# A change to a kernel

A Trainium2 kernel in raw Bass. Each change is traced through the code before it is run; then its result is given, and at the end why.

## The inputs

From the reference program:

~~~python
kernel_name = 'mk_adj_preln_d1_adj_r2_e80e70'
~~~

The reference program's inputs, by name, type and shape:

~~~text
x: float32 [2048, 256]
adj: int32 [2048, 2048]
nodemask: int32 [2048]
L0_gnn_h_target: float32 [2048, 256]
L0_gnn_ln1_scale: float32 [256]
L0_gnn_ln1_bias: float32 [256]
L0_gnn_Wq: float32 [256, 256]
L0_gnn_bq: float32 [256]
L0_gnn_Wk: float32 [256, 256]
L0_gnn_bk: float32 [256]
L0_gnn_Wv: float32 [256, 256]
L0_gnn_bv: float32 [256]
L0_gnn_Wo: float32 [256, 256]
L0_gnn_bo: float32 [256]
L0_gnn_ln2_scale: float32 [256]
L0_gnn_ln2_bias: float32 [256]
L0_gnn_W1: float32 [256, 1024]
L0_gnn_W2: float32 [1024, 256]
~~~

## The kernel

This version passes the check below. Parts that the changes do not touch are left out, as marked.

~~~python
from contextlib import ExitStack
import concourse.bass as bass
from concourse import mybir
ALU = mybir.AluOpType
ACT = mybir.ActivationFunctionType
AX = mybir.AxisListType
F32 = mybir.dt.float32
F32R = mybir.dt.float32r
I32 = mybir.dt.int32
P = 128
N = 2048
D = 256
H = 8
HD = D // H
F = 4 * D
EPS = 1e-5
NEG = 1e30
HUGE = 3e38
QSCALE = -float(HD) ** -0.5
NB = N // P
DC = D // P
FC = F // P
GT = 512
GB = GT // P
NG = N // GT
HG = P // HD
PAIR = 2 * P
NPAIR = N // PAIR
CH = 1024
UCH = 2 * N // CH
PCH = UCH * H
PAIRS_IN_BODY = 2
BCH = PAIRS_IN_BODY * PCH
BU = PAIRS_IN_BODY * H
TRIPS = NPAIR // PAIRS_IN_BODY
ROWS = UCH // 2
FULLS = 8
HALF = P // 2
TURNS = FULLS // 2
TBLOCKS = NB * ROWS // TURNS
VECTOR_FULLS = (0, 3, 4)
SCALAR_FULLS = (1, 2, 5, 6, 7)
PV_LAG = 2
SUM_LAG = PV_LAG + HG
DEN_STEP = 3
TURN_STEP = 5
PR = 4
PLACE = (0, 1, 3, 2)
MR = 16
CR = HG + 1
FR = 4
POOL_LOW = (1, 3)
VECTOR_LOW = tuple(f for f in range(FC) if f not in POOL_LOW)
def program(nc, x, adj, nodemask, h_target, ln1_scale, ln1_bias, Wq, bq, Wk, bk, Wv, bv, Wo, bo,
            ln2_scale, ln2_bias, W1, W2, out):
    with ExitStack() as ctx:
        def sb(name, shape, dt=F32):
            return ctx.enter_context(nc.sbuf_tensor(name, shape, dt))
        def sem(name):
            return ctx.enter_context(nc.semaphore(name))
        parts_scr = nc.dram_tensor("parts_scr", (2, D, N), F32).ap()
        bias_scr = nc.dram_tensor("bias_scr", (D,), F32).ap()
        ctx_scr = nc.dram_tensor("ctx_scr", (D, N), F32).ap()
        rden_scr = nc.dram_tensor("rden_scr", (NB, H, P), F32).ap()
        kst = sb("kst", [P, H, N], F32R)
        qst = sb("qst", [P, 2, H, PAIR], F32R)
        vals = sb("vals", [P, NB, D])
        prob = sb("prob", [P, PR, N])
        probT = sb("probT", [P, 2, NB, PAIR])
        mask = sb("mask", [P, 2, 2, N])
        cpart = sb("cpart", [P, CR, PAIR])
        csum = sb("csum", [P, PAIR])
        cin0 = sb("cin0", [P, DC, GT])
        cin1 = sb("cin1", [P, DC, GT])
        cin2 = sb("cin2", [P, DC, GT])
        htin = sb("htin", [P, GB, D])
        s1_row = sb("s1_row", [P, D])
        mv_t = sb("mv_t", [P, 2 * NG, GB, 2])
        rstd_t = sb("rstd_t", [P, 2 * NG, GB])
        wo = sb("wo", [P, DC, D])
        rows2 = sb("rows2", [P, 3, D])
        ident = sb("ident", [P, P])
        part_sel = sb("part_sel", [P, HD])
        minhalf = sb("minhalf", [P, MR])
        minrow = sb("minrow", [P, MR // 2])
        denrow = sb("denrow", [P, 2, 2, H])
        rden = sb("rden", [P, NB, H])
        rdenT = sb("rdenT", [2 * H, P])
        half_neg = sb("half_neg", [P, GB])
        nmask_i = wo[0:NB, 0, 0:P].bitcast(I32)
        nmask_r = wo[0:NB, 0, P:2 * P]
        bias_r = wo[0:5 * DC, 1, 0:P]
        bias_c = sb("bias_c", [P, 3 * DC])
        nmaskf = sb("nmaskf", [P, NB])
        kbias = sb("kbias", [P, DC])
        qbias_s = sb("qbias_s", [P, DC])
        stats = sb("stats", [P, GB, 6])
        mv = sb("mv", [P, 2, GB, 2])
        vareps = sb("vareps", [P, 2, GB])
        rstd = sb("rstd", [P, 2, GB])
        xs = [prob[:, 0:2, :].rearrange("p a (b d) -> p (a b) d", d=D), probT[:, 0, :, :]]
        turned_ring = prob[:, 2, :].rearrange("p (r c n) -> p r c n", r=2, c=DC)
        mask_i = prob[:, 3, :].bitcast(I32)
        spare = probT[:, 1, :, :].rearrange("p b t -> p (b t)")
        wqkv = spare[:, 0:3 * DC * D].rearrange("p (w c n) -> p w c n", w=3, c=DC)
        ofs = 3 * DC * D
        wo_early = spare[:, ofs:ofs + DC * D].rearrange("p (c n) -> p c n", c=DC)
        ofs += DC * D
        brow = spare[0:1, ofs:ofs + 3 * D].rearrange("p (r n) -> p r n", r=3)
        ofs += 3 * D
        small_f = spare[:, ofs:NB * PAIR]
        rest_bm = [htin[:, 0:2, :].rearrange("p b d -> p (b d)"), cin0[:, 0, :], cin0[:, 1, :],
                   cpart[:, 0:2, :].rearrange("p r t -> p (r t)")]
        bias_m = [[prob[:, 3, g * GT:(g + 1) * GT] for g in range(NG)], rest_bm]
        ring_hl = mask[:, 1, :, :].rearrange("p a n -> p (a n)").bitcast(F32R).rearrange(
            "p (r s n) -> p r s n", r=FR, s=2)
        kring = qst[:, :, :, :].rearrange("p b h t -> p (b h t)").rearrange("p (r s n) -> p r s n", r=FR, s=2)
        NS = 2 * NG
        stats_x = small_f[:, 0:6 * GB].rearrange("p (b s) -> p b s", s=6)
        stats_h = small_f[:, 6 * GB:12 * GB].rearrange("p (b s) -> p b s", s=6)
        ofs = 12 * GB
        mv_x = small_f[:, ofs:ofs + NS * GB * 2].rearrange("p (k b s) -> p k b s", k=NS, s=2)
        ofs += 2 * NS * GB
        eps_x, var_h, root_h, mean_r, nbias_h, nmean_x = (
            small_f[:, ofs + a * NS * GB:ofs + (a + 1) * NS * GB].rearrange("p (k b) -> p k b", k=NS)
            for a in range(6))
        mv_h, rstd_h = mv_t[:, :, :, :], rstd_t[:, :, :]
        w12 = mask[:, 0, :, :]
        k1 = kst[:, :, :].rearrange("p h n -> p (h n)")
        q1 = qst[:, :, :, :].rearrange("p b h t -> p b (h t)")
        w1h = q1[:, 0, :]
        w1l, w2h, w2l = (kst[:, h, :] for h in range(3))
        W1L_HEAD, W2H_HEAD, W2L_HEAD, HID_HEAD = range(4)
        NORM_PIECES = 2 * DC
        hidTh, hidTl = (k1[:, 3 * N + s * DC * GT:3 * N + (s + 1) * DC * GT].rearrange("p (c n) -> p c n", c=DC)
                        for s in range(2))
        gelh, gell = (k1[:, 4 * N + s * FC * GT:4 * N + (s + 1) * FC * GT].rearrange("p (c n) -> p c n", c=FC)
                      for s in range(2))
        rsps = [hid_place.bitcast(F32) for hid_place in (hidTh, hidTl, hidTh)]
        w1h_c, w1l_c = (w.rearrange("p (c f) -> p c f", c=DC) for w in (w1h, w1l))
        w2h_c, w2l_c = (w.rearrange("p (c d) -> p c d", c=FC) for w in (w2h, w2l))
        gel = prob[:, 0:2, :].rearrange("p a (c n) -> p (a c) n", n=GT)
        cin_rest = probT[:, :, :, :].rearrange("p b s t -> p (b s t)")[:, 0:DC * GT].rearrange(
            "p (c n) -> p c n", c=DC)
        cins = [cin0[:], cin1[:], cin2[:], cin_rest]
        rsps.append(probT[:, :, :, :].rearrange("p b s t -> p (b s t)")[:, DC * GT:2 * DC * GT].rearrange(
            "p (c n) -> p c n", c=DC))
        m1 = mask[:, 1, :, :].rearrange("p a n -> p (a n)")
        s2_bc, b2_bc, bo_bc = (rows2[:, k, :] for k in range(3))
        hid = m1[:, 1024:2048].rearrange("p (b d) -> p b d", d=D)
        xres = m1[:, 3072:4096].rearrange("p (b d) -> p b d", d=D)
        ht2 = vals[:, 0:2 * GB, :]
        score = [ctx.enter_context(nc.psum_tensor(f"score{i}", [P, CH], F32)) for i in range(2)]
        trA = ctx.enter_context(nc.psum_tensor("trA", [P, GT], F32))
        trB = ctx.enter_context(nc.psum_tensor("trB", [P, GT], F32))
        pv = ctx.enter_context(nc.psum_tensor("pv", [P, GT], F32))
        trC = ctx.enter_context(nc.psum_tensor("trC", [P, GT], F32))
        places = ((trA, trB), (pv, trC))
        bank = [score[0][:, 0:GT], score[0][:, GT:CH], score[1][:, 0:GT], score[1][:, GT:CH],
                trA[:, :], trB[:, :], pv[:, :], trC[:, :]]
        s_rows = sem("mask_and_biases_loaded")
        s_w1 = sem("ln1_scale_loaded")
        s_wq = sem("query_weights_loaded")
        s_wk = sem("key_weights_loaded")
        s_wv = sem("value_weights_loaded")
        s_wb = sem("bias_rows_loaded")
        s_wqs = sem("query_weights_scaled")
        s_mbi = sem("mask_spread_loaded")
        s_mb = sem("masked_bias_ready")
        s_neg = sem("mean_negated")
        s_ident = sem("identity_ready")
        s_brow = sem("bias_columns_loaded")
        s_browT = sem("bias_columns_turned")
        s_rowsf = sem("mask_as_float")
        s_rowsT = sem("mask_and_biases_turned")
        s_xin = [sem(f"group_loaded{g}") for g in range(2 * NG)]
        s_adj0 = sem("adj_loaded0")
        s_adj1 = sem("adj_loaded1")
        s_psel = sem("part_selector_ready")
        s_biases = sem("biases_copied")
        s_zero = sem("constants_zeroed")
        s_const = sem("constants_ready")
        s_stat = sem("stats_taken")
        s_mv1 = sem("moments_x")
        s_mv2 = sem("moments")
        s_pc = sem("pool_small_step")
        s_r2 = sem("rstd_ready")
        s_relu = sem("relu_done")
        s_xn = sem("normalised")
        s_cen = sem("target_centred_and_scaled")
        s_tp = sem("rows_transposed")
        s_tc = sem("transposes_shifted")
        s_prj = sem("projected")
        s_vp = sem("values_projected")
        s_hi = sem("high_part")
        s_lo = sem("low_part")
        s_ve = sem("values_copied")
        s_parts = [sem(f"parts_stored{r}") for r in range(FR + 2)]
        s_kst = [sem(f"keys_stacked{g}") for g in range(NG - 1)]
        s_klast = [sem(f"last_keys_stacked{hh}") for hh in range(HG)]
        s_own = sem("keys_copied_in_own_quadrant")
        s_bo = sem("value_bias_projected")
        s_bo1 = sem("output_bias_added")
        s_bo2 = sem("output_bias_ready")
        s_bst = sem("output_bias_stored")
        s_qst = [sem(f"queries_stacked{b}") for b in range(2)]
        s_q0 = sem("first_head_queries_stacked")
        s_htin = sem("targets_loaded")
        s_m0 = sem("first_mask_ready")
        s_m = sem("mask_ready")
        s_qk = sem("scores_ready")
        s_mx = sem("minimum_taken")
        s_nm = sem("minimum_of_row")
        s_exp = sem("exp_done")
        s_trD = sem("transposed_for_vector")
        s_trA = sem("transposed_for_scalar")
        s_evD = sem("copied_by_vector")
        s_evA = sem("copied_by_scalar")
        s_pv = sem("context_summed")
        s_ctx = sem("context_copied")
        s_sum = sem("parts_summed")
        s_sumc = sem("sums_copied")
        s_cst = [sem(f"context_stored{r}") for r in range(2)]
        s_den = sem("denominators")
        s_rt = sem("reciprocals_turned")
        s_rtc = sem("turned_reciprocals_copied")
        s_wol = sem("output_weights_loaded")
        s_w3 = sem("ln2_and_bias_loaded")
        s_w1l = sem("ffn_weights1_loaded")
        s_w2l = sem("ffn_weights2_loaded")
        s_w1s = sem("ffn_weights1_split")
        s_w2s = sem("ffn_weights2_split")
        s_cin = [sem(f"context_loaded{g}") for g in range(NG)]
        s_xr = sem("x_loaded")
        s_cn = sem("context_normalised")
        s_dst = sem("reciprocals_stored")
        s_rsp = [sem(f"reciprocals_spread{g}") for g in range(NG)]
        s_wo = sem("output_projected")
        s_h1 = sem("bias_added")
        s_h2 = sem("residual_added")
        s_st3 = sem("stats_taken3")
        s_mv3 = sem("moments3")
        s_p3 = sem("pool_small_step3")
        s_r3 = sem("rstd3_ready")
        s_n1 = sem("centred3")
        s_n2 = sem("ln2_affine")
        s_n3 = sem("ln2_masked")
        s_t3 = sem("ln2_transposed")
        s_c3 = sem("ln2_high_part")
        s_c3l = sem("ln2_low_part")
        s_f1 = sem("ffn1_done")
        s_g = sem("gelu_done")
        s_gl = sem("gelu_low_part_vector")
        s_glp = sem("gelu_low_part_pool")
        s_f2 = sem("ffn2_done")
        s_xh = sem("x_added")
        s_y1 = sem("ffn_added")
        s_out = sem("out_stored")
        def rows(a, g):
            return a.rearrange("(b p) d -> p b d", p=P)[:, g * GB:(g + 1) * GB, :]
        def wait(eng, s, value):
            if isinstance(value, int) and value <= 0:
                return
            eng.wait_ge(s, value)
        def turn_place(u, m):
            return places[(u + (1, 0, 0, 1)[m]) % 2]
        def product_place(u):
            return places[u % 2]
        def turned_bank(u, j):
            return turn_place(u, j // 2)[j % 2][:].rearrange("p (s t) -> p s t", t=HALF)
        def half_of_turned(u, j):
            c, m = divmod(j // 2, TURNS // ROWS)
            at = c * P + j % 2 * HALF
            return probT[:, u % 2, m * TBLOCKS:(m + 1) * TBLOCKS, at:at + HALF]
        def sum_at(v):
            return min(HG * (v + 1), NPAIR * H - 1)
        block = ctx.enter_context(nc.Block())
        STEPS = [("t", 0)] + [("s", g) for g in range(NG)] + [("t", g) for g in range(1, NG)]
        SOURCES = [k for k, (kind, _) in enumerate(STEPS) if kind == "s"]
        TARGETS = [k for k, (kind, _) in enumerate(STEPS) if kind == "t"]
        LAST_SOURCE = SOURCES[-1]
        def is_source(k):
            return STEPS[k][0] == "s"
        def sources_until(k):
            return sum(1 for j in SOURCES if j <= k)
        def targets_until(k):
            return k + 1 - sources_until(k)
        def tokens(k):
            return xs[k // NG][:, k % NG * GB:(k % NG + 1) * GB, :]
        def turned(k):
            return turned_ring[:, k % 2, :, :]
        def slice_of(k, c):
            return ((sources_until(k) if is_source(k) else targets_until(k)) - 1) * DC + c
        QUERY_SLOTS = (0, 1, 2, 3, 0, 1, 4, 5)
        def slot_of(k, c):
            return slice_of(k, c) % FR if is_source(k) else QUERY_SLOTS[slice_of(k, c)]
        def split_halves(k, c):
            r = slot_of(k, c)
            if r < FR:
                return (kring if is_source(k) else ring_hl)[:, r, :, :]
            return (cin1, cin2)[r - FR][:, :, :].bitcast(F32R)
        def stored_until(n):
            return [len([q for q in QUERY_SLOTS[:n] if q == r]) for r in range(FR + 2)]
        TURN_BANK = (0, 0, 0, 0, 0, 0, 4, 4)
        PROJECTION_BANK = (2, 6, 2, 6, 2, 6, 6, 6)
        def projection(k, m):
            return bank[PROJECTION_BANK[k] + m]
        def turn_bank(k, c):
            return bank[TURN_BANK[k] + c]
        QUADRANTS = (0, 0, 1, 1)
        KEY_QUADRANTS = (0, 1, 0, 1)
        def load_adj(sp, pair, s):
            b = 0 if s is s_adj0 else 1
            sp.dma_start(
                mask[:, b, :, :].bitcast(I32),
                adj[bass.ds(pair * PAIR, PAIR), :].rearrange("(b p) n -> p b n", p=P)).then_inc(s, 16)
        def load_queries(sp, pair, b, heads=slice(0, H), s=None):
            for quad in range(4):
                sp.dma_start(
                    qst[HD * quad:HD * (quad + 1), b, heads, :].bitcast(F32),
                    parts_scr[QUADRANTS[quad], :, bass.ds(pair * PAIR, PAIR)].rearrange(
                        "(h d) n -> d h n", d=HD)[:, heads, :]).then_inc(s_qst[b] if s is None else s, 16)
        @block.sync
        def _(sp):
            def load_rows(k):
                kind, g = STEPS[k]
                sp.dma_start(tokens(k), rows(x if kind == "s" else h_target, g)).then_inc(s_xin[k], 16)
            def load_weights(j, w, s):
                sp.dma_start(wqkv[:, j, :, :], w.rearrange("(c p) n -> p c n", p=P)).then_inc(s, 16)
# ... lines 330 to 348 left out
            def stack_quarter(k, hh, turn, s):
                g = STEPS[k][1]
                r = slice_of(k, 0) % FR
                quad = (hh + turn) % 4
                sp.dma_start(
                    kst[HD * quad:HD * (quad + 1), hh:H:HG, g * GT:(g + 1) * GT].bitcast(F32),
                    kring[HD * hh:HD * (hh + 1), r:r + DC, KEY_QUADRANTS[quad], :].bitcast(F32)
                ).then_inc(s, 16)
            def stack_keys(k):
                sp.wait_ge(s_lo, DC * (k + 1))
                for turn in range(1, 4):
                    for hh in range(HG):
                        stack_quarter(k, hh, turn, s_kst[STEPS[k][1]])
            def stack_last(hh):
                sp.wait_ge(s_lo, DC * (LAST_SOURCE + 1))
                for turn in range(1, 4):
                    stack_quarter(LAST_SOURCE, hh, turn, s_klast[hh])
            def store_queries(k):
                g = STEPS[k][1]
                for c in range(DC):
                    sp.wait_ge(s_lo, DC * k + c + 1)
                    sp.dma_start(
                        parts_scr[:, c * P:(c + 1) * P, g * GT:(g + 1) * GT].rearrange("s p n -> p s n"),
                        split_halves(k, c).bitcast(F32)).then_inc(s_parts[slot_of(k, c)], 16)
# ... lines 373 to 398 left out
            def store(i, v):
                p, c = v // DC, v % DC
                pair = i * PAIRS_IN_BODY + p
                sp.wait_ge(s_sumc, i * (BU // HG) + v + 1)
                sp.nop(nofuse=True)
                sp.dma_start(ctx_scr[c * P:(c + 1) * P, bass.ds(pair * PAIR, PAIR)],
                             csum[:]).then_inc(s_cst[v % 2], 16)
            def store_reciprocals(i, p):
                pair = i * PAIRS_IN_BODY + p
                sp.wait_ge(s_rtc, pair + 1)
                sp.nop(nofuse=True)
                sp.dma_start(rden_scr[bass.ds(pair * 2, 2), :, :].rearrange("b h q -> (b h) q"),
                             rdenT[:]).then_inc(s_dst, 16)
            def spread_reciprocals(g):
                sp.wait_ge(s_dst, 16 * (NPAIR // NG) * (g + 1))
                for h in range(H):
                    c, hh = h // HG, h % HG
                    sp.dma_start(
                        rsps[g][HD * hh:HD * (hh + 1), c, :].rearrange("p (b q) -> p b q", q=P),
                        rden_scr.rearrange("b h q -> h b q")[h:h + 1, g * GB:(g + 1) * GB, :].to_broadcast(
                            [HD, GB, P])).then_inc(s_rsp[g], 16)
            def refill(i, p):
                pair = i * PAIRS_IN_BODY + p
                sp.wait_ge(s_mx, pair * PCH + PCH)
                sp.nop(nofuse=True)
                load_adj(sp, pair + 2, (s_adj0, s_adj1)[p])
                sp.wait_ge(s_qk, pair * PCH + PCH)
                sp.nop(nofuse=True)
                load_queries(sp, pair + 2, p)
            def load_context(g):
                sp.dma_start(cins[g], ctx_scr[:, g * GT:(g + 1) * GT].rearrange("(c p) n -> p c n", p=P)
                             ).then_inc(s_cin[g], 16)
            def load_ahead():
                sp.wait_ge(s_mx, (NPAIR - 1) * PCH)
                for j, (w, s) in enumerate(((W1, s_w1l), (W2, s_w2l))):
                    sp.dma_start(w12[:, j, :].rearrange("p (c f) -> p c f", f=w.shape[1]),
                                 w.rearrange("(c p) f -> p c f", p=P)).then_inc(s, 16)
                sp.wait_ge(s_cst[0], 16 * (NPAIR - 1))
                sp.wait_ge(s_cst[1], 16 * (NPAIR - 2))
                for g in range(NG - 1):
                    load_context(g)
# ... lines 440 to 446 left out
            def body(i, first, last):
                for p in range(PAIRS_IN_BODY):
                    if not (first and p == 0):
                        store(i, DC * p - 1)
                    if not (first and p == 0):
                        store_reciprocals(i, p - 1)
                    store(i, DC * p)
                    if not last:
                        refill(i, p)
            body(0, True, False)
            with sp.Fori(1, TRIPS - 1) as i:
                body(i, False, False)
            i = TRIPS - 1
            store(i, -1)
            store_reciprocals(i, -1)
            store(i, 0)
            load_ahead()
            store(i, 1)
            sp.wait_ge(s_qk, (NPAIR - 1) * PCH + UCH * (HID_HEAD + 1))
            spread_reciprocals(0)
            spread_reciprocals(1)
# ... lines 468 to 471 left out
            def load_target(g):
                sp.wait_ge(s_h2, GB * g)
                sp.dma_start(htin[:], rows(h_target, g)).then_inc(s_htin, 16)
            sp.wait_ge(s_mx, NPAIR * PCH)
            sp.dma_start(xres, rows(x, 0)).then_inc(s_xr, 16)
            load_target(1)
            store(TRIPS, -1)
            store_reciprocals(TRIPS - 1, 1)
            for r in range(2):
                sp.wait_ge(s_cst[r], 16 * (NPAIR * DC // 2))
            load_context(NG - 1)
            spread_reciprocals(NG - 1)
# ... lines 484 to 497 left out
        def _(pool):
# ... lines 499 to 506 left out
            PIECES = 16
            step = [0]
            def small(ins):
                step[0] += 1
                ins.then_inc(s_pc, 1)
                pool.wait_ge(s_pc, step[0])
# ... lines 513 to 527 left out
            def convert(b, k, s, count):
                w = 2 * N // PIECES
                a = mask[:, b, :, :].rearrange("p a n -> p (a n)")[:, k * w:(k + 1) * w]
                pool.wait_ge(s, count)
                pool.nop(nofuse=True)
                pool.tensor_scalar(a, a.bitcast(I32), 0.0, NEG, ALU.is_equal, ALU.mult).then_inc(s_m, 1)
            WPIECES, SPLITS, SPLIT_FROM = 8, 4, 4
            NORM_FROM = 13
            def normalise(g):
                w = DC * GT // NORM_PIECES
                pool.wait_ge(s_cin[g], 16)
                pool.wait_ge(s_rsp[g], 16 * H)
                for k in range(NORM_PIECES):
                    c, at = k * w // GT, slice(k * w % GT, k * w % GT + w)
                    pool.tensor_tensor(cins[g][:, c, at], cins[g][:, c, at], rsps[g][:, c, at],
                                       ALU.mult).then_inc(s_cn, 1)
            def split_weights(j, low, k):
# ... lines 545 to 547 left out
                s, loaded = ((s_w1s, s_w1l), (s_w2s, s_w2l))[j]
                done = (NPAIR - 1) * PCH
                if not low:
                    if k == 0:
# ... lines 552 to 559 left out
            def stack_own(k, roots, quads=range(HG)):
                g = STEPS[k][1]
                r = slice_of(k, 0) % FR
                pool.wait_ge(s_lo, DC * (k + 1))
                pool.wait_ge(s_r2, roots)
                for hh in quads:
                    at = slice(HD * hh, HD * (hh + 1))
                    pool.tensor_copy(kst[at, hh:H:HG, g * GT:(g + 1) * GT],
                                     kring[at, r:r + DC, KEY_QUADRANTS[hh], :]).then_inc(s_own, 1)
                pool.wait_ge(s_own, HG * g + quads[-1] + 1)
# ... lines 570 to 599 left out
            body(0, False)
            for i in range(1, TRIPS - 1):
                body(i, False)
            body(TRIPS - 1, True)
            def norm3(g):
                b = g % 2
                pool.wait_ge(s_mv3, GB * (g + 1))
                small3(pool.tensor_scalar(vareps[:, b, :], mv[:, b, :, 1], EPS, None, ALU.add))
                if g >= 2:
                    pool.wait_ge(s_n2, GB * (g - 1))
                pool.tensor_tensor(rstd[:, b, :], vareps[:, b, :], half_neg[:], ALU.pow).then_inc(s_r3, 1)
            step3 = [0]
            def small3(ins):
                step3[0] += 1
                ins.then_inc(s_p3, 1)
                pool.wait_ge(s_p3, step3[0])
            def add_x(g):
                pool.wait_ge(s_n3, GB * (g + 1))
                pool.wait_ge(s_xr, 16 * (g + 1))
                for j in range(GB):
                    pool.tensor_tensor(xres[:, j, :], xres[:, j, :], ht2[:, g % 2 * GB + j, :], ALU.add).then_inc(s_xh, 1)
            def gelu_low(g):
                for f in POOL_LOW:
                    pool.wait_ge(s_g, 2 * (FC * g + f + 1))
                    pool.tensor_tensor(gell[:, f, :], gel[:, f, :], gelh[:, f, :].bitcast(F32),
                                       ALU.subtract).then_inc(s_glp, 1)
# ... lines 626 to 634 left out
        def _(act):
# ... lines 636 to 639 left out
            def relu(k):
                n = sources_until(k)
                act.wait_ge(s_neg, n - 1)
                for j in range(GB):
                    t = tokens(k)[:, j, :]
                    act.activation(t, t, ACT.Relu, bias=nmean_x[:, k, j:j + 1]).then_inc(s_relu, 1)
            def normalise(k):
                act.wait_ge(s_r2, k + 1)
                for j in range(GB):
                    t = tokens(k)[:, j, :]
                    act.activation(t, t, ACT.Identity, bias=nbias_h[:, k, j:j + 1],
                                   scale=rstd_h[:, k, j:j + 1]).then_inc(s_xn, 1)
            def high(k, c):
                act.wait_ge(s_prj, DC * k + c + 1)
                before = slice_of(k, c) - FR
                if before >= 0 and is_source(k):
                    act.wait_ge(s_kst[before // DC], 16 * 3 * HG)
                    act.wait_ge(s_own, HG * (before // DC + 1))
                elif not is_source(k) and stored_until(slice_of(k, c))[slot_of(k, c)]:
                    act.wait_ge(s_parts[slot_of(k, c)], 16 * stored_until(slice_of(k, c))[slot_of(k, c)])
                act.activation(split_halves(k, c)[:, 0, :], projection(k, c), ACT.Identity,
                               bias=(kbias if is_source(k) else qbias_s)[:, c:c + 1]).then_inc(s_hi, 1)
            def copy_values(k, half):
                at = STEPS[k][1] * GB + 2 * half
                act.wait_ge(s_vp, 2 * (sources_until(k) - 1) + half + 1)
                act.activation(vals[:, at:at + 2, :], bank[4 + half].rearrange("p (b d) -> p b d", d=D),
                               ACT.Copy).then_inc(s_ve, 1)
            normalise(0)
            act.wait_ge(s_wq, 16)
            act.activation(wqkv[:, 0, :, :], wqkv[:, 0, :, :], ACT.Copy, scale=QSCALE).then_inc(s_wqs, 1)
            normalise(1)
            relu(2)
            for k in range(LAST_SOURCE + 1):
                high(k, 0)
                high(k, 1)
                if k in SOURCES:
                    normalise(k + 1)
                if 1 <= k <= 2:
                    relu(k + 2)
                if k == LAST_SOURCE:
                    normalise(k + 2)
                if is_source(k):
                    copy_values(k, 0)
                    copy_values(k, 1)
            def exps(i, t):
                p, c, h = t // (ROWS * H), t % ROWS, t // ROWS % H
                wait(act, s_nm, i * (BCH // 2) + t + 1)
                if t % (ROWS * H) == 0:
                    wait(act, s_den, i * PAIRS_IN_BODY + p - 1)
                a = prob[:, PLACE[t % PR], :]
                act.activation(a, a, ACT.Exp, bias=minrow[:, t % (MR // 2):t % (MR // 2) + 1], scale=-1.0,
                               accum_out=denrow[:, p % 2, c, h:h + 1]).then_inc(s_exp, 1)
            def copy_full(i, u, j):
                at = SCALAR_FULLS.index(j)
                if isinstance(i, int) and i == 0 and u == 1 and at == 0:
                    act.wait_ge(s_bst, 16)
                if isinstance(i, int) and i == 0 and u == 0 and at == 0:
                    act.wait_ge(s_tp, DC * len(STEPS))
                if at == 0:
                    wait(act, s_pv, i * BU + u - 1)
                wait(act, s_trA, (i * BU + u) * len(SCALAR_FULLS) + at + 1)
                act.activation(half_of_turned(u, j), turned_bank(u, j), ACT.Copy).then_inc(s_evA, 1)
            def copy_context(i, u):
                wait(act, s_pv, i * BU + u + 1)
                n = i * BU + u
                if n >= CR and n % HG == CR % HG:
                    act.wait_ge(s_sum, n // HG)
                act.activation(cpart[:, n % CR, :], product_place(u)[0][:, 0:PAIR], ACT.Copy).then_inc(s_ctx, 1)
            def copy_sum(i, v):
                wait(act, s_sum, i * (BU // HG) + v + 1)
                wait(act, s_cst[(v + 1) % 2], 16 * (i * (BU // HG // 2) + (v + 1) // 2))
                at = sum_at(i * (BU // HG) + v)
                act.activation(csum[:], product_place(at)[1][:, 0:PAIR], ACT.Copy).then_inc(s_sumc, 1)
            def step(i, w, first, over):
                def due(lag):
                    return not (first and w < lag) and not (over and w >= lag)
                if due(1):
                    copy_full(i, w - 1, 1)
                    exps(i, ROWS * (w - 1) + 1)
                    copy_full(i, w - 1, 2)
                if due(SUM_LAG) and (w - SUM_LAG) % HG == 0:
                    copy_sum(i, (w - SUM_LAG) // HG)
                if due(PV_LAG):
                    copy_context(i, w - PV_LAG)
                if due(0):
                    exps(i, ROWS * w)
                if due(1):
                    copy_full(i, w - 1, 5)
                    copy_full(i, w - 1, 6)
                    copy_full(i, w - 1, 7)
            high(5, 0)
            high(5, 1)
            normalise(7)
            high(6, 0)
            exps(0, 0)
            high(6, 1)
            high(7, 0)
            high(7, 1)
            for w in range(1, BU):
                step(0, w, True, False)
            for i in range(1, TRIPS):
                for w in range(BU):
                    step(i, w, False, False)
            def copy_rest(j):
                act.wait_ge(s_trD, (NPAIR * H - 1) * len(VECTOR_FULLS) + VECTOR_FULLS.index(j) + 1)
                act.activation(half_of_turned(-1, j), turned_bank(-1, j), ACT.Copy).then_inc(s_evD, 1)
            exps(TRIPS, -1)
            copy_rest(0)
            copy_full(TRIPS, -1, 1)
            copy_full(TRIPS, -1, 2)
            copy_rest(3)
            copy_context(TRIPS, -2)
            copy_rest(4)
            for j in (5, 6, 7):
                copy_full(TRIPS, -1, j)
            copy_context(TRIPS, -1)
            def mask3(g):
                for j in range(GB):
                    act.wait_ge(s_n2, GB * g + j + 1)
                    if g >= 2:
                        act.wait_ge(s_xh, GB * (g - 1))
                    act.activation(ht2[:, g % 2 * GB + j, :], hid[:, j, :], ACT.Copy,
                                   scale=nmaskf[:, g * GB + j:g * GB + j + 1]).then_inc(s_n3, 1)
            def copy3(g):
                for c in range(DC):
                    act.wait_ge(s_t3, DC * g + c + 1)
                    if g == 0:
                        act.wait_ge(s_cn, NORM_PIECES * (NG - 1))
                    else:
                        act.wait_ge(s_f1, FC * g)
                        act.wait_ge(s_c3l, DC * g)
                    act.activation(hidTh[:, c, :], bank[2 + c], ACT.Copy).then_inc(s_c3, 1)
            def gelu(g):
                for f in range(FC):
                    act.wait_ge(s_f1, FC * g + f + 1)
                    if g >= 1:
                        act.wait_ge(s_f2, GB * g)
                    for dst in (gel[:, f, :], gelh[:, f, :]):
                        act.activation(dst, bank[4 + f % 2], ACT.Gelu_apprx_tanh).then_inc(s_g, 1)
            mask3(0)
            copy3(0)
            copy_sum(TRIPS, -1)
            for g in range(NG):
                gelu(g)
                if g + 1 < NG:
                    mask3(g + 1)
                    copy3(g + 1)
        @block.vector
        def _(dve):
            count = [0]
            def moments(k, src_stats, dst, s_dst):
                for j in range(GB):
                    dve.bn_stats(src_stats[:, j, :], tokens(k)[:, j, :]).then_inc(s_stat, 1)
                count[0] += GB
                dve.wait_ge(s_stat, count[0])
                for j in range(GB):
                    dve.bn_aggr(dst[:, k, j, :], src_stats[:, j, :]).then_inc(s_dst, 1)
            def moments_x(k):
                n = sources_until(k)
                dve.wait_ge(s_xin[k], 16)
                if n > 1:
                    dve.wait_ge(s_mv1, GB * (n - 1))
                moments(k, stats_x, mv_x, s_mv1)
                dve.wait_ge(s_mv1, GB * n)
                if k == SOURCES[0]:
                    for j in range(GB):
                        t = tokens(k)[:, j, :]
                        dve.tensor_scalar(t, t, mv_x[:, k, j, 0:1], 0.0, ALU.subtract, ALU.max).then_inc(s_relu, 1)
                else:
                    dve.tensor_scalar(nmean_x[:, k, :], mv_x[:, k, :, 0], -1.0, None, ALU.mult).then_inc(s_neg, 1)
            def moments_h(k):
                if is_source(k):
                    dve.wait_ge(s_relu, GB * sources_until(k))
                else:
                    dve.wait_ge(s_xin[k], 16)
                if k >= 1:
                    dve.wait_ge(s_mv2, GB * k)
                moments(k, stats_h, mv_h, s_mv2)
            def masked_bias(g):
                if g == 0:
                    dve.wait_ge(s_mbi, 16)
                    dve.wait_ge(s_biases, 3)
                for c in reversed(range(DC)):
                    dve.tensor_scalar(bias_m[c][g], mask_i[:, g * GT:(g + 1) * GT], 1.0, bias_c[:, c:c + 1],
                                      ALU.is_equal, ALU.mult).then_inc(s_mb, 1)
            def shift(k):
                g = STEPS[k][1]
                dve.wait_ge(s_mb, DC * (g + 1))
                for c in range(DC):
                    dve.wait_ge(s_tp, DC * k + c + 1)
                    if k >= 2 and c == 0:
                        dve.wait_ge(s_prj, DC * (k - 1))
                        wait(dve, s_vp, 2 * sources_until(k - 2))
                    dve.scalar_tensor_tensor(turned(k)[:, c, :], turn_bank(k, c), bias_c[:, 2 * DC + c:2 * DC + c + 1],
                                             bias_m[c][g], ALU.mult, ALU.add).then_inc(s_tc, 1)
            def low(k, chunks=range(DC)):
                for c in chunks:
                    dve.wait_ge(s_hi, DC * k + c + 1)
                    halves = split_halves(k, c)
                    dve.scalar_tensor_tensor(halves[:, 1, :], projection(k, c),
                                             (kbias if is_source(k) else qbias_s)[:, c:c + 1],
                                             halves[:, 0, :].bitcast(F32), ALU.add, ALU.subtract).then_inc(s_lo, 1)
            def output_bias():
                dve.wait_ge(s_wb, 48)
                dve.wait_ge(s_bo, 1)
                dve.tensor_tensor(brow[:, 2, :], projection(SOURCES[0], 0)[0:1, 0:D], brow[:, 0, :], ALU.add).then_inc(s_bo1, 1)
                dve.wait_ge(s_bo1, 1)
                dve.tensor_tensor(brow[:, 2, :], brow[:, 2, :], brow[:, 1, :], ALU.add).then_inc(s_bo2, 1)
            dve.wait_ge(s_rowsT, 1)
            dve.tensor_copy(nmaskf[:], bank[7][:, 0:NB]).then_inc(s_rowsT, 1)
            moments_h(0)
            moments_x(1)
            moments_h(1)
            masked_bias(0)
            shift(0)
            moments_x(2)
            shift(1)
            moments_h(2)
            low(0)
            moments_x(3)
            low(1)
            masked_bias(1)
            shift(2)
            moments_h(3)
            moments_x(4)
            low(2)
            output_bias()
            masked_bias(2)
            shift(3)
            moments_h(4)
            moments_h(5)
            low(3)
            masked_bias(3)
            shift(4)
            moments_h(6)
            moments_h(7)
            low(4)
            dve.tensor_reduce(part_sel[:], ident[:].rearrange("p (j d) -> p d j", d=HD), AX.X,
                              ALU.add).then_inc(s_psel, 1)
            dve.wait_ge(s_adj0, 16)
            m0 = mask[:, 0, :, :].rearrange("p a n -> p (a n)")
            dve.tensor_scalar(m0, m0.bitcast(I32), 0.0, NEG, ALU.is_equal, ALU.mult).then_inc(s_m0, 1)
            shift(5)
            def copy_full(i, u, j):
                at = VECTOR_FULLS.index(j)
                if isinstance(i, int) and i == 0 and u == 1 and at == 0:
                    dve.wait_ge(s_bst, 16)
                if isinstance(i, int) and i == 0 and u == 0 and at == 0:
                    dve.wait_ge(s_tp, DC * len(STEPS))
                if at == 0:
                    wait(dve, s_pv, i * BU + u - 1)
                wait(dve, s_trD, (i * BU + u) * len(VECTOR_FULLS) + at + 1)
                dve.tensor_copy(half_of_turned(u, j), turned_bank(u, j)).then_inc(s_evD, 1)
            def masked_min(i, n):
# ... lines 894 to 904 left out
                dve.tensor_tensor_reduce(
                    out=prob[:, PLACE[t % PR], half * CH:(half + 1) * CH], in0=score[n % 2][:],
                    in1=mask[:, p % 2, c, half * CH:(half + 1) * CH], scale=1.0, scalar=HUGE,
                    op0=ALU.add, op1=ALU.min, accum_out=minhalf[:, n % MR:n % MR + 1]).then_inc(s_mx, 1)
            def copy_reciprocals(pair, u):
                dve.wait_ge(s_rt, pair + 1)
                wait(dve, s_dst, 16 * pair)
                dve.tensor_copy(rdenT[:], product_place(u)[1][0:2 * H, PAIR:PAIR + P]).then_inc(s_rtc, 1)
            def denominators(i, p):
                pair = i * PAIRS_IN_BODY + p
                wait(dve, s_exp, (pair + 1) * ROWS * H)
                d = denrow[:, p % 2, :, :].rearrange("p b h -> p (b h)")
                o = rden[:].rearrange("p b h -> p (b h)")[:, bass.ds(pair * 2 * H, 2 * H)]
                dve.reciprocal(o, d).then_inc(s_den, 1)
            def centre(g, js=range(GB)):
                if g == 0 and 0 in js:
                    dve.wait_ge(s_w1, 16)
                    dve.wait_ge(s_htin, 16)
                elif g > 0:
                    dve.wait_ge(s_htin, 16 * (g + 1))
                for j in js:
                    dve.scalar_tensor_tensor(htin[:, j, :], htin[:, j, :], mv_h[:, TARGETS[g], j, 0:1], s1_row[:],
                                             ALU.subtract, ALU.mult).then_inc(s_cen, 1)
            def step(i, w, first, over):
                def due(lag):
                    return not (first and w < lag) and not (over and w >= lag)
# ... lines 931 to 935 left out
                if due(1):
                    copy_full(i, w - 1, 3)
                if i == TRIPS - 1 and w >= BU - GB:
                    centre(0, (w - (BU - GB),))
                if w % H == TURN_STEP and due(H):
# ... lines 941 to 960 left out
            for w in range(1, BU):
                step(0, w, True, False)
            for i in range(1, TRIPS):
                for w in range(BU):
                    step(i, w, False, False)
            def middle(g):
# ... lines 967 to 983 left out
                if g == 0:
                    denominators(TRIPS, -1)
                gelu_low(g - 1, 2)
                gelu_low(g - 1, 3)
# ... lines 988 to 1009 left out
            def back(g, j):
                if g >= 0:
                    dve.wait_ge(s_f2, GB * g + j + 1)
                    dve.wait_ge(s_xh, GB * g + j + 1)
                    dve.tensor_tensor(xres[:, j, :], bank[6 + j % 2][:, 0:D], xres[:, j, :],
                                      ALU.add).then_inc(s_y1, 1)
            def hidden_low(g):
                for c in range(DC):
                    dve.wait_ge(s_c3, DC * g + c + 1)
                    dve.tensor_tensor(hidTl[:, c, :], bank[2 + c], hidTh[:, c, :].bitcast(F32),
                                      ALU.subtract).then_inc(s_c3l, 1)
            def gelu_low(g, f):
                if g >= 0 and f not in POOL_LOW:
                    dve.wait_ge(s_g, 2 * (FC * g + f + 1))
                    dve.tensor_tensor(gell[:, f, :], gel[:, f, :],
                                      gelh[:, f, :].bitcast(F32), ALU.subtract).then_inc(s_gl, 1)
            middle(0)
            hidden_low(0)
            dve.wait_ge(s_sumc, NPAIR * DC)
            copy_reciprocals(NPAIR - 1, -1)
            for g in range(NG):
                if g + 1 < NG:
# ... lines 1032 to 1041 left out
        def _(pe):
# ... lines 1043 to 1047 left out
            def keep_busy(times):
                for _ in range(times):
                    pe.transpose(bank[4][:, 0:P], ident[:], ident[:])
# ... lines 1051 to 1094 left out
            def output_bias():
                pe.wait_ge(s_wb, 48)
                pe.wait_ge(s_lo, DC * SOURCES[0] + 1)
                for c in range(DC):
                    mm = pe.matmul(projection(SOURCES[0], 0)[0:1, 0:D], bias_c[:, DC + c:DC + c + 1], wo_early[:, c, :],
                                   start=(c == 0), stop=(c == DC - 1))
                mm.then_inc(s_bo, 1)
# ... lines 1102 to 1115 left out
            def scores(i, n):
                p, h, c, half = n // PCH, n // UCH % H, (n % UCH) // 2, n % 2
                wait(pe, s_mx, i * BCH + n - 1)
                for k in range(CH // GT):
                    at = half * CH + k * GT
                    mm = pe.matmul(score[n % 2][:, k * GT:(k + 1) * GT],
                                   qst[:, p % 2, h, c * P:(c + 1) * P], kst[:, h, at:at + GT],
                                   start=True, stop=True)
                mm.then_inc(s_qk, 1)
            def turn_probs(i, u, m):
# ... lines 1126 to 1140 left out
                elif n >= 1:
                    pe.wait_ge(s_ctx, n)
                    wait(pe, s_sumc, (n - 1) // HG)
                    wait(pe, s_rtc, (n + 1 - TURN_STEP) // H)
                if m % (TURNS // ROWS) == 0:
                    pe.wait_ge(s_exp, t + 1)
                place = turn_place(n, m)
                for b in range(TBLOCKS):
                    col = (at * TBLOCKS + b) * P
                    for half in range(2):
                        rows_of = slice(half * HALF, (half + 1) * HALF)
                        mm = pe.transpose(place[half][:, b * HALF:(b + 1) * HALF],
                                          prob[rows_of, PLACE[t % PR], col:col + P], ident[rows_of, rows_of])
                        if b == TBLOCKS - 1:
                            mm.then_inc(s_trD if 2 * m + half in VECTOR_FULLS else s_trA, 1)
            def place_free(n):
                over = 0 if n == NPAIR * H - 1 else 1
                pe.wait_ge(s_evD, (n + 1) * len(VECTOR_FULLS) + over)
                pe.wait_ge(s_evA, (n + 1) * len(SCALAR_FULLS) + over)
            def context(i, u):
                h = u % H
                n = i * BU + u
                place_free(n)
                dst = product_place(n)[0]
                for k in range(NB // HG):
                    for j in range(HG):
                        sblk = HG * k + j
                        mm = pe.matmul(dst[HD * j:HD * (j + 1), 0:PAIR], vals[:, sblk, h * HD:(h + 1) * HD],
                                       probT[:, u % 2, sblk, :], start=(k == 0), stop=(k == NB // HG - 1))
                mm.then_inc(s_pv, 1)
            def sum_parts(i, v):
                v = i * (BU // HG) + v
                pe.wait_ge(s_ctx, HG * (v + 1))
                dst = product_place(sum_at(v))[1]
                for j in range(HG):
                    mm = pe.matmul(dst[HD * j:HD * (j + 1), 0:PAIR], part_sel[:], cpart[:, (HG * v + j) % CR, :],
                                   start=True, stop=True)
                mm.then_inc(s_sum, 1)
            def turn_reciprocals(pair, u):
                pe.wait_ge(s_den, pair + 1)
                pe.matmul(product_place(u)[1][0:2 * H, PAIR:PAIR + P],
                          rden[:, 2 * pair:2 * pair + 2, :].rearrange("p b h -> p (b h)"), ident[:],
                          start=True, stop=True).then_inc(s_rt, 1)
            def step(i, w, first, over):
                def due(lag):
                    return not (first and w < lag) and not (over and w >= lag)
                if due(0):
                    if w % H == 0:
                        pe.wait_ge(s_qst[w // H], 64 * (i + 1))
                    if i == 0 and w < HG:
                        keys_ready(w)
                    scores(i, UCH * w)
                if due(1):
                    turn_probs(i, w - 1, 0)
                if due(0):
                    scores(i, UCH * w + 1)
                if due(1):
                    turn_probs(i, w - 1, 1)
                if due(SUM_LAG) and (w - SUM_LAG) % HG == 0:
                    place_free(i * BU + w - PV_LAG)
                    sum_parts(i, (w - SUM_LAG) // HG)
                if due(PV_LAG):
                    context(i, w - PV_LAG)
                if w % H == TURN_STEP and due(H):
                    turn_reciprocals((i * BU + w) // H - 1, w - PV_LAG)
                if due(0):
                    scores(i, UCH * w + 2)
                if due(1):
                    turn_probs(i, w - 1, 2)
                    turn_probs(i, w - 1, 3)
                if due(0):
                    scores(i, UCH * w + 3)
            def keys_ready(hh):
                pe.wait_ge(s_klast[hh], 16 * 3)
                pe.wait_ge(s_own, HG * (NG - 1) + hh + 1)
            project(5, 0)
            pe.wait_ge(s_tc, (LAST_SOURCE + 2) * DC)
            pe.wait_ge(s_lo, (LAST_SOURCE + 1) * DC)
            for g in range(NG - 1):
                pe.wait_ge(s_kst[g], 16 * 3 * HG)
            pe.wait_ge(s_q0, 64)
            keys_ready(0)
            scores(0, 0)
            turn(6)
            project(5, 1)
            scores(0, 1)
            project(6, 0)
            scores(0, 2)
            turn(7)
            project(6, 1)
            scores(0, 3)
            project(7, 0)
            project(7, 1)
            pe.wait_ge(s_qst[0], 64)
            pe.wait_ge(s_psel, 1)
            for w in range(1, BU):
                step(0, w, True, False)
            for i in range(1, TRIPS):
                for w in range(BU):
                    step(i, w, False, False)
            def project_out(g, js=range(GB)):
                if g == 0:
                    pe.wait_ge(s_wol, 16)
                    pe.wait_ge(s_mx, NPAIR * PCH - 1)
                else:
                    pe.wait_ge(s_h1, GB * g)
                pe.wait_ge(s_cn, NORM_PIECES * (g + 1))
                for j in js:
                    for c in range(DC):
                        mm = pe.matmul(bank[j // 2][:, D * (j % 2):D * (j % 2) + D],
                                       cins[g][:, c, j * P:(j + 1) * P], wo[:, c, :],
                                       start=(c == 0), stop=(c == DC - 1))
                    mm.then_inc(s_wo, 1)
            def drained():
                pe.wait_ge(s_evD, NPAIR * H * len(VECTOR_FULLS))
                pe.wait_ge(s_evA, NPAIR * H * len(SCALAR_FULLS))
                pe.wait_ge(s_ctx, NPAIR * H)
            def turn3(g):
                for c in range(DC):
                    for j in range(GB):
                        if c == 0:
                            pe.wait_ge(s_n3, GB * g + j + 1)
                        mm = pe.transpose(bank[2 + c][:, j * P:(j + 1) * P],
                                          ht2[:, g % 2 * GB + j, c * P:(c + 1) * P], ident[:])
                    mm.then_inc(s_t3, 1)
            def split_products(dst, w, a, first, last):
                (wh, wl), (ah, al) = w, a
                pe.matmul(dst, wh, ah, start=first, stop=False)
                pe.matmul(dst, wh, al, start=False, stop=False)
                return pe.matmul(dst, wl, ah, start=False, stop=last)
            def ffn1(g):
                pe.wait_ge(s_c3l, DC * (g + 1))
                if g == 0:
                    pe.wait_ge(s_w1s, 2 * 8)
                for f in range(FC):
                    if g * FC + f >= 2:
                        pe.wait_ge(s_g, 2 * (g * FC + f - 1))
                    for c in range(DC):
                        at = slice(f * P, (f + 1) * P)
                        mm = split_products(bank[4 + f % 2], (w1h_c[:, c, at], w1l_c[:, c, at]),
                                            (hidTh[:, c, :], hidTl[:, c, :]), c == 0, c == DC - 1)
                    mm.then_inc(s_f1, 1)
            def ffn2(g, js):
                if g == 0 and 0 in js:
                    pe.wait_ge(s_w2s, 2 * 8)
                for j in js:
                    if GB * g + j >= 2:
                        pe.wait_ge(s_y1, GB * g + j - 1)
                    for f in range(FC):
                        if j == 0:
                            if f in POOL_LOW:
                                pe.wait_ge(s_glp, len(POOL_LOW) * g + POOL_LOW.index(f) + 1)
                            else:
                                pe.wait_ge(s_gl, len(VECTOR_LOW) * g + VECTOR_LOW.index(f) + 1)
                        at = slice(j * P, (j + 1) * P)
                        mm = split_products(bank[6 + j % 2][:, 0:D],
                                            (gelh[:, f, at], gell[:, f, at]),
                                            (w2h_c[:, f, :], w2l_c[:, f, :]), f == 0, f == FC - 1)
                    mm.then_inc(s_f2, 1)
            project_out(0)
            turn_probs(TRIPS, -1, 0)
            turn_probs(TRIPS, -1, 1)
            context(TRIPS, -2)
            turn_probs(TRIPS, -1, 2)
            turn_probs(TRIPS, -1, 3)
            project_out(1, (0, 1))
            context(TRIPS, -1)
            turn3(0)
            project_out(1, (2, 3))
            turn_reciprocals(NPAIR - 1, -1)
            sum_parts(TRIPS, -1)
            drained()
            for g in range(NG):
                ffn1(g)
                if g == 0:
                    pe.wait_ge(s_sumc, NPAIR * DC)
                    pe.wait_ge(s_rtc, NPAIR)
                ffn2(g, range(GB - 1))
                if g + 1 < NG:
                    turn3(g + 1)
                ffn2(g, (GB - 1,))
                if g + 2 < NG:
                    project_out(g + 2)
_INS = ["x", "adj", "nodemask", "L0_gnn_h_target", "L0_gnn_ln1_scale", "L0_gnn_ln1_bias",
        "L0_gnn_Wq", "L0_gnn_bq", "L0_gnn_Wk", "L0_gnn_bk", "L0_gnn_Wv", "L0_gnn_bv", "L0_gnn_Wo",
        "L0_gnn_bo", "L0_gnn_ln2_scale", "L0_gnn_ln2_bias", "L0_gnn_W1", "L0_gnn_W2"]
def kernel(**inputs):
    import numpy as np
    import concourse.bacc as bacc
    from concourse.bass_utils import run_bass_kernel_spmd
    nc = bacc.Bacc("TRN2", target_bir_lowering=False, num_devices=1, dynamic_dma_scratch_size=1024)
    arrays, args = {}, []
    for name in _INS:
        a = np.ascontiguousarray(inputs[name])
        arrays[f"in_{name}"] = a
        args.append(nc.dram_tensor(f"in_{name}", a.shape, mybir.dt.from_np(a.dtype), kind="ExternalInput").ap())
    out = nc.dram_tensor("out_0", (N, D), F32, kind="ExternalOutput").ap()
    program(nc, *args, out)
    r = run_bass_kernel_spmd(nc, [arrays], core_ids=[0])
    return r.results[0]["out_0"]
~~~

## The check

Each version is built for the chip and then run in the instruction-level simulator with its race detector on. The run must end, and the outputs must be finite and agree with the reference within bounds. A version can fail by a data race, a semaphore race, a deadlock, NaN or inf, wrong values, a read of memory that it has not written, or a refusal by the build. The simulator fills memory that was never written with NaN and refuses most reads of bytes that still belong to an earlier tile.

## Change 1, to the kernel above

~~~diff
--- before.py
+++ after.py
@@ -149,7 +149,7 @@
         s2_bc, b2_bc, bo_bc = (rows2[:, k, :] for k in range(3))
         hid = m1[:, 1024:2048].rearrange("p (b d) -> p b d", d=D)
         xres = m1[:, 3072:4096].rearrange("p (b d) -> p b d", d=D)
-        ht2 = vals[:, 0:2 * GB, :]
+        ht2 = prob[:, 2, :].rearrange("p (b d) -> p b d", d=D)
         score = [ctx.enter_context(nc.psum_tensor(f"score{i}", [P, CH], F32)) for i in range(2)]
         trA = ctx.enter_context(nc.psum_tensor("trA", [P, GT], F32))
         trB = ctx.enter_context(nc.psum_tensor("trB", [P, GT], F32))
@@ -752,7 +752,6 @@
             copy_rest(4)
             for j in (5, 6, 7):
                 copy_full(TRIPS, -1, j)
-            copy_context(TRIPS, -1)
             def mask3(g):
                 for j in range(GB):
                     act.wait_ge(s_n2, GB * g + j + 1)
@@ -777,6 +776,7 @@
                     for dst in (gel[:, f, :], gelh[:, f, :]):
                         act.activation(dst, bank[4 + f % 2], ACT.Gelu_apprx_tanh).then_inc(s_g, 1)
             mask3(0)
+            copy_context(TRIPS, -1)
             copy3(0)
             copy_sum(TRIPS, -1)
             for g in range(NG):
@@ -1254,7 +1254,6 @@
             def drained():
                 pe.wait_ge(s_evD, NPAIR * H * len(VECTOR_FULLS))
                 pe.wait_ge(s_evA, NPAIR * H * len(SCALAR_FULLS))
-                pe.wait_ge(s_ctx, NPAIR * H)
             def turn3(g):
                 for c in range(DC):
                     for j in range(GB):
@@ -1313,6 +1312,7 @@
             for g in range(NG):
                 ffn1(g)
                 if g == 0:
+                    pe.wait_ge(s_ctx, NPAIR * H)
                     pe.wait_ge(s_sumc, NPAIR * DC)
                     pe.wait_ge(s_rtc, NPAIR)
                 ffn2(g, range(GB - 1))
~~~

### Trace

1. The diff, hunk by hunk.
 - `ht2` moves from `vals[:, 0:2 * GB, :]` to `prob[:, 2, :]`, viewed as (b d).
 - On the activation engine, `copy_context(TRIPS, -1)` moves from before `mask3(0)` to between `mask3(0)` and `copy3(0)`. It touches s_pv, s_ctx, cpart and PSUM `pv`.
 - `drained()` loses `pe.wait_ge(s_ctx, NPAIR * H)`.
 - The same wait is added after `ffn1(0)`, before `ffn2`.

2. Shape and type. `prob[:, 2, :]` has N = 2048 floats; d=D=256 gives b = 8 = 2*GB, so index `g % 2 * GB + j` stays in 0..7. `prob` is F32 as `vals` was, and it is SBUF, legal for the ScalarE write, the PE transpose read and the Pool read. No space is added.

3. Which other names cover prob row 2? `turned_ring` covers it, for the projections only. `xs` and `gel` use rows 0:2; `mask_i` and part of `bias_m` use row 3. The ring of scores uses PLACE = (0, 1, 3, 2). Of 128 rows, t = 124, 125, 126, 127 land in rows 0, 1, 3, 2. The last probability row (t = 127) therefore sits exactly where `mask3(0)` will write.

4. Can `mask3(0)` overwrite t = 127 before PE has turned it? Its readers are `turn_probs(TRIPS, -1, 2)` and `(…, 3)`, since m // 2 = 1 selects the second row. ScalarE first runs `copy_full(TRIPS, -1, j)` for j in 5, 6, 7. For j = 7, at = 4, and the wait is s_trA >= 63*5 + 5 = 320. The 320th increment is on the final transpose (b = 7, half = 1) of m = 3. The Trainium skill's TensorE page says matmuls complete in program order, so both halves of every block have been read. The wait precedes `mask3(0)` in ScalarE's FIFO. The earlier in-place Exp on those bytes is ordered as well, through s_exp, PE and s_trA. The minimum's write is older still, through s_nm.

5. Later trips. `mask3(1)` writes blocks 4..7, which have no newer user. `mask3(2)` returns to blocks 0..3 after s_xh >= 4, which is `add_x(0)`; `turn3(0)` was already awaited in `copy3(0)` by s_t3 >= 2. `mask3(3)` needs s_xh >= 8, and `copy3(1)` saw s_t3 >= 4. `gelu` writes prob rows 0 and 1 only, so it never meets row 2.

6. Does the reordering on ScalarE deadlock? `mask3(0)` waits on s_n2 from `middle(0)`, partly left out. PE reaches the last `context` only after `project_out(1, (0, 1))`, which waits s_h1 >= 4 from that stage. `context(TRIPS, -1)` waits s_evD >= 192 and s_evA >= 320, all incremented before `mask3(0)`. Its s_pv = 64 then releases the moved copy, or waits for it harmlessly. `turn3(0)` needs s_n3, given by `mask3(0)`, and comes before `sum_parts`, the first printed consumer of s_ctx = 64. The last turns can ask for at most s_ctx = 63, supplied by `copy_context(TRIPS, -2)`, still ahead. `copy3(0)` needs s_t3, and PE has finished `context` by then. No cycle appears in the printed lines; whether hidden lines of `middle` wait on s_ctx cannot be read, though nothing they visibly touch is cpart or pv.

7. Pool: `normalise(NG - 1)` needs the last `copy_sum`, which already followed `copy3(0)`, so its required position after `norm3(0)` does not change.

8. Does dropping the wait in `drained()` expose bank 4? `copy_context(TRIPS, -2)` reads trA = bank 4, and `ffn1(0)` writes banks 4 and 5. But `sum_parts(TRIPS, -1)`, just before `drained()`, has v = 16 - 1 = 15 and waits `s_ctx, HG * (v + 1)` = 64. PE therefore holds that value before `ffn1(0)` anyway. The last context copy reads `pv` = bank 6, first rewritten by `ffn2`, behind the same wait twice. The removed line was redundant.

9. PE after `context(-1)`: `turn3(0)` writes banks 2 and 3, `project_out(1, (2, 3))` bank 1, `turn_reciprocals` and `sum_parts` bank 7. None is bank 6, so the later read of `pv` meets no PE write.

10. cpart: n = 63 uses slot 63 % 5 = 3, last holding n = 58, read by sum 14. The copy for n = 61 (61 % 4 = 1) waited s_sum >= 15, which covers it. `vals` is no longer overwritten, so the last context's read of blocks 0..7 needs no guard against `mask3(0)`.

11. probT reuse: `load_context(NG - 1)` waits for the final stores, behind `copy_sum`, s_sum and s_ctx = 64. The last reciprocals leave PE after `context(-1)`. Both orders remain.

12. Forecast: a pass. The riskiest access is `mask3(0)` writing prob row 2 over the last probabilities, closed by ScalarE's s_trA >= 320 wait in `copy_full(TRIPS, -1, 7)`. The remaining doubt is the unseen part of `middle`.

Verdict before the run: it passes the check (chance of passing: 90 in 100).

### Result

The version passed the check. It also gave the right result on a Trainium2 chip.

## Why change 1 passed

A near version failed with a data race:

~~~text
RaceCondition: Single-core race (core 0)
WRITE(vals) without proper synchronization with prior op READ(vals) which is PE instruction #5847, but this WRITE is only synchronized with PE instructions through #5842.
Prior Instruction I-11920 :  PE Matmult wait:S[copied_by_scalar]>=320 out=[dt.float32@pv_set:[[512, 32], [1, 256]]] in=[dt.float32@probT_set+4096:[[8192, 128], [1, 256]], dt.float32@vals_set+224:[[4096, 128], [1, 32]]] start_tensor_calc=True stop_tensor_calc=False tile_size=(128, 32) tile_position=(0, 0) 
[cut]
~~~

From that version to this one:

~~~diff
--- before.py
+++ after.py
@@ -150,5 +150,5 @@
         hid = m1[:, 1024:2048].rearrange("p (b d) -> p b d", d=D)
         xres = m1[:, 3072:4096].rearrange("p (b d) -> p b d", d=D)
-        ht2 = vals[:, 0:2 * GB, :]
+        ht2 = prob[:, 2, :].rearrange("p (b d) -> p b d", d=D)
         score = [ctx.enter_context(nc.psum_tensor(f"score{i}", [P, CH], F32)) for i in range(2)]
         trA = ctx.enter_context(nc.psum_tensor("trA", [P, GT], F32))
~~~

The easiest place to break is `mask3(0)`. It now runs on ScalarE before `copy_context(TRIPS, -1)`, so it starts without that copy's wait `s_pv` >= 64 (4*16 - 1 + 1).

With `ht2 = vals[:, 0:2 * GB, :]` that wait was what kept the write behind `context(TRIPS, -1)`. The near version still had that line. Its message names the WRITE(vals) and a PE matmult that reads `vals_set+224` (head 7, block 0), writes `pv_set` and waits `copied_by_scalar` >= 320. That is the first product of the last context. The write was synchronised only through PE #5842, and the read is #5847. In the starting kernel the copy stood before `mask3(0)` and protected the same bytes.

`ht2` now lies in `prob[:, 2, :]`. The last user there is probability row t = 127, since `PLACE[127 % 4]` is 2. PE reads it in `turn_probs(TRIPS, -1, 2)` and `(…, 3)`. ScalarE waits `s_trA` >= 63*5 + 5 = 320 in `copy_full(TRIPS, -1, 7)`, before `mask3(0)`. The 320th increment is on the last of those transposes, and the Trainium skill's TensorE page says matmuls complete in program order. The deciding rule, that an engine's write must be synchronised with another engine's earlier reads of its bytes, shows in the message; the closing wait is in the code.

The trace in hindsight. Step 4 decided it, with the placement of t = 127 from step 3; step 10 named the `vals` read that the near version raced on. Recounted: 128 rows, `s_trA` 320, `s_evD` 192, v = 15 giving `s_ctx` 64, cpart slot 3 last held by n = 58, and `s_sum` >= 15 at n = 61. Step 6 rested partly on the left-out lines of `middle`; the pass settles its doubt that they might wait on the last `s_ctx`. Step 10's "no longer overwritten" holds for the printed lines. The chip gave the right result too.

To carry over. When a copy out of PSUM moves behind a write on the same engine, list the SBUF reads that its wait also ordered. If the written buffer moves as well, find the last reader of the new bytes and the wait ahead of the write that covers its final instruction.
